# A change to a kernel

A Trainium2 kernel in raw Bass. Each change is traced through the code before it is run; then its result is given, and at the end why.

## The inputs

From the reference program:

~~~python
kernel_name = 'mk_seq_preln_d1_jaxref_r8_21dd88'
~~~

The reference program's inputs, by name, type and shape:

~~~text
L0_attn_h_t: float32 [8, 1024, 128]
L0_attn_W_DQ: float32 [128, 32]
L0_attn_b_DQ: float32 [32]
L0_attn_W_UQ: float32 [32, 1024]
L0_attn_b_UQ: float32 [1024]
L0_attn_W_DKV: float32 [128, 32]
L0_attn_b_DKV: float32 [32]
L0_attn_W_UK: float32 [32, 1024]
L0_attn_b_UK: float32 [1024]
L0_attn_W_UV: float32 [32, 1024]
L0_attn_b_UV: float32 [1024]
L0_attn_W_QR: float32 [32, 256]
L0_attn_b_QR: float32 [256]
L0_attn_W_KR: float32 [128, 32]
L0_attn_b_KR: float32 [32]
L0_attn_W_O: float32 [1024, 128]
L0_attn_b_O: float32 [128]
L0_ffn_w_gate: float32 [352, 128]
L0_ffn_w_up: float32 [352, 128]
L0_ffn_w_down: float32 [128, 352]
~~~

## The kernel

This version passes the check below. Parts that the changes do not touch are left out, as marked.

~~~python
from contextlib import ExitStack
import concourse.bass as bass
from concourse import mybir
F32 = mybir.dt.float32
F32R = mybir.dt.float32r
BF16 = mybir.dt.bfloat16
F16 = mybir.dt.float16
U32 = mybir.dt.uint32
ALU = mybir.AluOpType
ACT = mybir.ActivationFunctionType
AX = mybir.AxisListType
P = 128
# ... lines 13 to 19 left out
class Chain:
    def __init__(self, sem, per_pass):
# ... lines 22 to 27 stand in the diff
    def wait(self):
        if self.n:
            self.eng.wait_ge(self.sem, self.base + self.n)
    def link(self, ins):
        self.mark(ins)
        self.wait()
    def end(self):
        assert self.n == self.per_pass, (self.n, self.per_pass)
def mla_fp4_ffn_kernel(nc, x, W_DQ, b_DQ, W_UQ, b_UQ, W_DKV, b_DKV, W_UK, b_UK, W_UV, b_UV,
                       W_QR, b_QR, W_KR, b_KR, W_O, b_O, w_gate, w_up, w_down, out):
    B, S, D = x.shape
    DC = W_DQ.shape[1]
    DR = W_KR.shape[1]
    H = W_QR.shape[1] // DR
    DK = W_UQ.shape[1] // H
    I = w_gate.shape[0]
    LAT = DC + DR
    NT = S // P
# ... lines 46 to 53 left out
    IK = [(k, min(P, I - k)) for k in range(0, I, P)]
    NIK = len(IK)
    NB_H = I // FP4_BLOCK
# ... lines 57 to 60 left out
    with ExitStack() as ctx:
# ... lines 62 to 65 left out
        def sem(name):
            return ctx.enter_context(nc.semaphore(name))
        scores_ps = [bank(f"scores_ps{i}") for i in range(2)]
        rowmax_ps = [bank(f"rowmax_ps{i}") for i in range(2)]
        values_ps = [bank(f"values_ps{i}") for i in range(2)]
# ... lines 71 to 77 stand in the diff
        minus_half = sb("minus_half", [P, NT])
        wd = sb("wd", [P, 2 * LAT])
# ... lines 80 to 90 left out
        wdown_raw = sb("wdown_raw", [P, I])
# ... lines 92 to 100 left out
        wgu_t = sb("wgu_t", [P, 2, I])
        wdown_t = sb("wdown_t", [P, NIK, D])
        x_in = sb("x_in", [P, NT, D])
        stats = sb("stats", [P, NT, 6])
# ... lines 105 to 120 left out
        row_max = sb("row_max", [P, NT])
# ... lines 122 to 138 left out
        xq_t = sb("xq_t", [P, P])
        tanh_g = sb("tanh_g", [P, I])
        gated = sb("gated", [P, I])
        hidden = sb("hidden", [P, I])
        hq = sb("hq", [P, I])
# ... lines 144 to 146 left out
        quant_h = [sb(f"quant_h{i}", [P, n]) for i, n in enumerate((NB_H,) * 3 + (I, I))]
        x_loaded, w_loaded = sem("x_loaded"), sem("w_loaded")
        res_loaded = [sem(f"res_loaded{i}") for i in range(2)]
        out_stored = [sem(f"out_stored{i}") for i in range(2)]
        consts_ready, ident_zeroed, bias_low_moved = sem("consts_ready"), sem("ident_zeroed"), sem("bias_low_moved")
        setup_pe, setup_act, absorb_low, absorb_ready = sem("setup_pe"), sem("setup_act"), sem("absorb_low"), sem("absorb_ready")
        chain_s = Chain(sem("chain_s"), 9 * (2 * NIK + 1))
        var_ready, rstd_ready, xn_ready = sem("var_ready"), sem("rstd_ready"), sem("xn_ready")
        xn_transposed, xn_t_ready = sem("xn_transposed"), sem("xn_t_ready")
# ... lines 156 to 162 stand in the diff
        shift_ready, shift_loaded = sem("shift_ready"), sem("shift_loaded")
        scores_ready, prob_ready, prob_lo_ready = sem("scores_ready"), sem("prob_ready"), sem("prob_lo_ready")
        prob_used = [sem(f"prob_used{i}") for i in range(NRING)]
        values_used = [sem(f"values_used{i}") for i in range(2)]
        chain_h = Chain(sem("chain_h"), 2)
        ctx_transposed, ctx_t_ready = sem("ctx_transposed"), sem("ctx_t_ready")
# ... lines 169 to 178 stand in the diff
        class Quantizer:
            def __init__(self, chain, temps, src, dst):
# ... lines 181 to 188 left out
            def largest(self):
                self.chain.wait()
                self.chain.mark(nc.vector.tensor_reduce(self.max, self.src, AX.X, ALU.max, apply_absolute_value=True))
            def scales(self):
                self.chain.wait()
                self.chain.mark(nc.vector.tensor_scalar(self.scale, self.max, 1.0 / FP4_MAX, FP4_MIN_SCALE, ALU.mult, ALU.max))
            def invert(self):
                self.chain.wait()
                self.chain.mark(nc.vector.reciprocal(self.inv, self.scale))
            def divide(self):
                self.chain.wait()
                self.chain.mark(nc.vector.tensor_tensor(self.blocks(self.a), self.src, self.spread(self.inv), ALU.mult))
            def exponents(self):
                self.chain.wait()
                self.chain.mark(nc.vector.tensor_scalar(self.b.bitcast(U32), self.a.bitcast(U32), EXPONENT_BITS, None,
                                                        ALU.bitwise_and))
            def steps(self):
                self.chain.wait()
                self.chain.mark(nc.vector.tensor_scalar(self.b, self.b, 1.0, ROUND_HALF, ALU.max, ALU.mult))
            def add(self):
                self.chain.wait()
                self.chain.mark(nc.vector.scalar_tensor_tensor(out=self.a, in0=self.a, scalar=TIES_DOWN, in1=self.b,
                                                               op0=ALU.mult, op1=ALU.add))
            def subtract(self):
                self.chain.wait()
                self.chain.mark(nc.vector.tensor_tensor(self.a, self.a, self.b, ALU.subtract))
            def store(self):
                self.chain.wait()
                return nc.vector.tensor_tensor(self.dst, self.blocks(self.a), self.spread(self.scale), ALU.mult)
        def tile_of(b, h, stage):
            back = stage - 1
            bb, j = (b - 1, h - back) if h >= back else (b - 2, h - back + NT)
            return bb, j, b * H + h - NT - back
        def in_stage(b, h, stage):
            return not isinstance(b, int) or b * H + h - NT - (stage - 1) >= 0
# ... lines 224 to 233 left out
        def _(sp):
            count = [0]
            def load(dst, src):
                sp.dma_start(dst, src).then_inc(w_loaded, 16)
# ... lines 238 to 242 left out
            sp.dma_start(x_in[:, :, :], x[0].rearrange("(j p) d -> p j d", p=P)).then_inc(x_loaded, 16)
# ... lines 244 to 267 left out
            sp.dma_start(bo_row[:, :], row(b_O)).then_inc(out_stored[0], 16)
            sp.dma_start(bdkv_row[:, :], row(b_DKV)).then_inc(out_stored[1], 16)
            sp.wait_ge(absorb_low, 1)
            sp.dma_start(absorb[QK - 1:QK, :, 0, :].bitcast(F32), absorb_l[QK - 1:QK, :, :].bitcast(F32)).then_inc(bias_low_moved, 16)
            sp.dma_start(absorb[QK - 1:QK, :, 1, :].bitcast(F32), absorb_l[QK - 1:QK, :, :].bitcast(F32)).then_inc(bias_low_moved, 16)
            def load_x(b):
                sp.wait_ge(xn_ready, 2 * b)
                sp.dma_start(x_in[:, :, :], x[bass.ds(b, 1), :, :].rearrange("a (j p) d -> p (a j) d", p=P))\
                  .then_inc(x_loaded, 16)
            def load_shift(n, h):
                sp.wait_ge(shift_ready, 2 * (n + 1))
                for k, part in enumerate((shift_hi, shift_lo)):
                    sp.dma_start(q_lo[h % NQ][LAT + k:LAT + k + 1, :].bitcast(F32).rearrange("a (j s) -> a j s", s=P),
                                 part[:, :].bitcast(F32)).then_inc(shift_loaded, 16)
            def load_residual(b, j, i):
                sp.dma_start(x_res[:, j % 2, :], x[bass.ds(b, 1), j * P:(j + 1) * P, :].rearrange("a p d -> (a p) d"))\
                  .then_inc(res_loaded[j % 2], 16)
            def store(b, j, i):
                sp.wait_ge(y_ready, i + 1)
                sp.dma_start(out[bass.ds(b, 1), j * P:(j + 1) * P, :].rearrange("a p d -> (a p) d"), y[:, j % 2, :])\
                  .then_inc(out_stored[j % 2], 16)
            def batch(b, par):
                last = isinstance(b, int) and b == B - 1
                for h in range(H):
                    if in_stage(b, h, 1):
                        load_residual(*tile_of(b, h, 1))
                    if in_stage(b, h, 3):
                        store(*tile_of(b, h, 3))
                    if h == 3 and not (isinstance(b, int) and b + 2 >= B):
                        load_x(b + 2)
                    if not (last and h == H - 1):
                        load_shift(b * H + h + 1, (h + 1) % H)
# ... lines 300 to 312 stand in the diff
        def _(pool):
            pool.memset(ident[:, :], 0.0).then_inc(ident_zeroed, 1)
            pool.wait_ge(ident_zeroed, 1)
            pool.affine_select(out=ident[:, :], in_=ident[:, :], compare_op=ALU.not_equal, fill=1.0, base=0,
# ... lines 317 to 323 left out
            def batch(b, par):
                last = isinstance(b, int) and b == B - 1
                for h in range(H):
                    n = b * H + h
                    for u in range(NSTEP):
                        r = u % NRING
# ... lines 330 to 338 stand in the diff
            all_batches(pool, batch)
            for j in range(NT):
                inverse_std2((B - 1) * NT + j)
        @block.scalar
        def _(act):
# ... lines 344 to 346 left out
            for h in range(H):
                act.wait_ge(setup_pe, 2 * h + 1)
                for r in range(3):
                    nc.scalar.copy(head_t[:, r * DC:(r + 1) * DC], miscA[:, 0:DC])
                for r in range(2):
                    nc.scalar.copy(head_t[:, W3 + r:W3 + r + 1], miscA[:, DC:DC + 1])
                nc.scalar.copy(head_t[:, QK:QK + 2 * DC + 1], miscA[:, DC + 1:3 * DC + 2]).then_inc(setup_act, 1)
                act.wait_ge(setup_pe, 2 * h + 2)
                nc.scalar.mul(absorb_f[:, h, 0:DC], miscB[0:QK, 0:DC], SCALE).then_inc(setup_act, 1)
                at = h * DC % P
                nc.scalar.copy(wvo[at:at + DC, h * DC // P, :], miscB[0:DC, P:2 * P]).then_inc(setup_act, 1)
# ... lines 358 to 381 left out
            def copy_context_t(i, src):
                act.wait_ge(ctx_transposed, i + 1)
                nc.scalar.copy(context_t[:, :], src[:, 0:H * DC]).then_inc(ctx_t_ready, 1)
            def copy_xq_t(i, src):
# ... lines 386 to 392 stand in the diff
                full, m = (NIK - 1) * P, IK[-1][1]
                nc.scalar.copy(hq_t[:, 0:full], src[:, 0:full]).then_inc(hq_t_ready, 1)
                nc.scalar.copy(hq_t[0:m, full:full + P], src[0:m, full:full + P]).then_inc(hq_t_ready, 1)
            def batch(b, par):
                last = isinstance(b, int) and b == B - 1
                for h in range(H):
# ... lines 399 to 401 left out
                    for u in range(NSTEP):
# ... lines 403 to 407 left out
                            q_high(n + 2, h + 2, 1)
                        if u == 2 and in_stage(b, h, 1):
# ... lines 410 to 416 stand in the diff
                                if h == 3:
                                    keys_high(b + 1, nxt, half, misc[half])
                                if h == 4:
# ... lines 420 to 427 stand in the diff
                copy_xn_t(0, half, misc[half])
            for half in range(2):
# ... lines 430 to 436 left out
            nc.scalar.copy(wgu_t[:, 0, :], miscA[:, 0:I]).then_inc(setup_act, 1)
            nc.scalar.copy(wgu_t[:, 1, :], miscB[:, 0:I]).then_inc(setup_act, 1)
            act.wait_ge(setup_pe, 2 * H + 3)
            for t, (k, m) in enumerate(IK):
# ... lines 441 to 454 stand in the diff
                nc.vector.memset(row_sum_inv[:, half, :], 1.0).then_inc(values_used[half], 1)
            nc.vector.memset(ones_row[:, :], 1.0).then_inc(consts_ready, 1)
            nc.vector.memset(minus_half[:, :], -0.5).then_inc(consts_ready, 1)
            for r in range(2):
# ... lines 459 to 470 stand in the diff
                chain_ln.link(nc.vector.tensor_tensor(squares, stats[:, :, 2], stats[:, :, 5], ALU.add))
                nc.vector.tensor_scalar(mean[:, :], total, 0.5, None, ALU.mult)
                nc.vector.tensor_scalar(var, squares, 1.0 / D, LN_EPS, ALU.mult, ALU.add)
                chain_ln.link(nc.vector.scalar_tensor_tensor(out=between, in0=diff, scalar=0.25, in1=diff,
                                                             op0=ALU.mult, op1=ALU.mult))
                nc.vector.tensor_tensor(var_eps[:, :], var, between, ALU.add).then_inc(var_ready, 1)
                chain_ln.end()
            def normalize_x(b, half):
                dve.wait_ge(rstd_ready, b + 1)
                for j in range(half * NT // 2, (half + 1) * NT // 2):
                    ins = nc.vector.tensor_scalar(xn[:, j, :], x_in[:, j, :], mean[:, j:j + 1], rstd[:, j:j + 1],
                                                  ALU.subtract, ALU.mult)
                ins.then_inc(xn_ready, 1)
            def keys_low(b, par, half, src):
                dve.wait_ge(k_hi_ready, 6 * b + 3 * half + 3)
                nc.vector.scalar_tensor_tensor(out=keys[par][LAT:P, cols(half)], in0=src[LAT:P, :],
                                               scalar=bias_k[LAT:P, 0:1], in1=k_hi2[LAT:P, cols(half)],
                                               op0=ALU.add, op1=ALU.subtract).then_inc(k_lo_ready, 1)
            def cq_low(b, par, half, src):
                dve.wait_ge(cq_hi_ready, 2 * b + half + 1)
                rows = slice(DC, 2 * DC)
                nc.vector.scalar_tensor_tensor(out=cq[par][rows, cols(half)], in0=src[rows, :],
                                               scalar=bias_q[rows, 0:1], in1=cq[par][rows, cols(half)],
                                               op0=ALU.add, op1=ALU.subtract).then_inc(cq_ready, 1)
            def split_values(b, par):
# ... lines 496 to 504 left out
                nc.vector.tensor_tensor(lo, c_rest[:, :, :], mid, ALU.subtract).then_inc(c_ready, 1)
                chain_c.end()
            def q_low(n, h, half):
                dve.wait_ge(q_hi_ready, 2 * n + half + 1)
                nc.vector.tensor_tensor(q_lo[h % NQ][0:LAT, cols(half)], q_bank[half][0:LAT, :],
                                        q_hi[h % NQ][0:LAT, cols(half)], ALU.subtract).then_inc(q_lo_ready, 1)
# ... lines 511 to 514 left out
            def max_of_rows(n, h):
                dve.wait_ge(probe_reduced, NSTEP * (n + 1))
                nc.vector.tensor_reduce(row_max[:, :], tile_max[:, h % 2, :, :], AX.X, ALU.max).then_inc(max_ready, 1)
            def shift(n):
                dve.wait_ge(max_transposed, n + 1)
                nc.vector.tensor_scalar(shift_hi[:, :], miscA[0:NT, 0:P], -1.0, None, ALU.mult).then_inc(shift_ready, 1)
                dve.wait_ge(shift_ready, 2 * n + 1)
                nc.vector.scalar_tensor_tensor(out=shift_lo[:, :], in0=miscA[0:NT, 0:P], scalar=-1.0, in1=shift_hi[:, :],
                                               op0=ALU.mult, op1=ALU.subtract).then_inc(shift_ready, 1)
            def normalize(n, h, par, half):
# ... lines 525 to 531 left out
                nc.vector.tensor_tensor(context[par][:, 4 * half:4 * half + 4, h * DC:(h + 1) * DC], ctx_sum[:, half, :, :],
                                        row_sum_inv[:, half, :].unsqueeze(2).to_broadcast([P, 4, DC]),
                                        ALU.mult).then_inc(values_used[half], 1)
            def residual(b, j, i, src):
                dve.wait_ge(attn_out, i + 1)
                dve.wait_ge(res_loaded[j % 2], 16 * (b * (NT // 2) + j // 2 + 1))
                nc.vector.tensor_tensor(x2[:, j % NX2, :], src[:, 0:D], x_res[:, j % 2, :], ALU.add).then_inc(x2_ready, 1)
            def statistics2(j, i):
                chain_x.begin(dve, i)
                dve.wait_ge(x2_ready, i + 1)
                chain_x.mark(nc.vector.bn_stats(stats2[:, :], x2[:, j % NX2, :]))
            def aggregate2():
                chain_x.mark(nc.vector.bn_aggr(mean_var2[:, :], stats2[:, :]))
            def variance2(i):
                chain_x.wait()
                nc.vector.tensor_scalar(var_eps2[:, :], mean_var2[:, 1:2], LN_EPS, None, ALU.add).then_inc(var2_ready, 1)
            def normalize_x2(j, i):
                dve.wait_ge(rstd2_ready, i + 1)
# ... lines 550 to 563 stand in the diff
                nc.vector.tensor_tensor(y[:, j % 2, :], src[:, 0:D], x2[:, j % NX2, :], ALU.add).then_inc(y_ready, 1)
            xquant = Quantizer(chain_x, quant_x, x2n[:, :], xq[:, :])
            hquant = Quantizer(chain_h2, quant_h, hidden[:, :], hq[:, :])
            def batch(b, par):
                last = isinstance(b, int) and b == B - 1
                for h in range(H):
# ... lines 570 to 572 left out
                    s1, s2, s3 = (in_stage(b, h, k) for k in (1, 2, 3))
                    def probe_step(u):
                        ahead, k = (u + PLEAD) // NSTEP, (u + PLEAD) % NSTEP
                        if not (last and h + ahead >= H):
                            probe_max(n + ahead, h + ahead, k)
                    probe_step(0)
                    if not (last and h + 2 >= H):
# ... lines 580 to 587 stand in the diff
                    probe_step(4)
                    if not (isinstance(b, int) and b == 0 and h == 0):
                        normalize(n - 1, (h - 1) % H, par if h > 0 else nxt, 1)
# ... lines 591 to 596 stand in the diff
                            nc.vector.memset(row_max[:, :], 0.0)
                    probe_step(6)
# ... lines 599 to 646 stand in the diff
                                keys_low(b + 1, nxt, half, misc[half])
                            if h == 4:
# ... lines 649 to 677 stand in the diff
            dve.wait_ge(setup_act, 3 * H + 2)
            nc.vector.tensor_tensor(absorb_l[2 * DC:QK, :, :], absorb_f[2 * DC:QK, :, :], absorb[2 * DC:QK, :, 0, :],
                                    ALU.subtract).then_inc(absorb_low, 1)
# ... lines 681 to 693 left out
            shift(0)
            chain_s.begin(dve, 0)
            for t in range(2 * NIK + 1):
# ... lines 697 to 701 left out
                for part in (wquant.largest, wquant.scales, wquant.invert, wquant.divide, wquant.exponents,
                             wquant.steps, wquant.add, wquant.subtract):
                    part()
                chain_s.mark(wquant.store())
# ... lines 706 to 738 stand in the diff
            tr = nc.tensor.transpose
# ... lines 740 to 744 left out
            def project_keys(b, half, dst):
                pe.wait_ge(xn_t_ready, 2 * b + half + 1)
                mm(dst[:, :], wd[:, :], xn_t[:, cols(half)], start=True, stop=True).then_inc(k_projected, 1)
# ... lines 748 to 750 left out
            def project_cq(b, half, dst):
                mm(dst[0:3 * DC, :], wdq[:, :], xn_t[:, cols(half)], start=True, stop=True).then_inc(cq_projected, 1)
# ... lines 753 to 774 left out
            def turn_max(n):
                pe.wait_ge(max_ready, n + 1)
                tr(miscA[0:NT, 0:P], row_max[:, :], ident[:, :]).then_inc(max_transposed, 1)
# ... lines 778 to 788 left out
            def values(n, v, par):
# ... lines 790 to 794 left out
                for s in range(4):
                    blk = slice(s * P, (s + 1) * P)
                    mm(values_ps[half][:, s * CW:(s + 1) * CW], prob_hi[:, r, blk], cval[par][:, t, 0:CW],
                       start=(t == 0 and s == 0), stop=False, skip_group_check=True)
                    last = mm(values_ps[half][:, s * CW + DC:(s + 1) * CW], prob_lo[:, r, blk], cval[par][:, t, DC:CW],
                              start=False, stop=(t == NT - 1), skip_group_check=True)
                last.then_inc(prob_used[r], 1)
            def turn_context(b, j, par, dst):
                pe.wait_ge(values_used[j // 4], (b + 1) * H + 1)
                for k in range(2):
                    last = tr(dst[:, k * P:(k + 1) * P], context[par][:, j, k * P:(k + 1) * P], ident[:, :])
                last.then_inc(ctx_transposed, 1)
            def attention_out(i, dst):
                pe.wait_ge(ctx_t_ready, i + 1)
                for k in range(2):
                    mm(dst[:, 0:D], context_t[:, k * P:(k + 1) * P], wvo[:, k, :], start=(k == 0), stop=False)
                mm(dst[:, 0:D], ones_row[:, :], bias_row[:, :], start=False, stop=True).then_inc(attn_out, 1)
            def turn_xq(i, dst):
                pe.wait_ge(xq_ready, i + 1)
# ... lines 814 to 820 stand in the diff
                for t, (k, m) in enumerate(IK):
                    last = tr(dst[0:m, t * P:(t + 1) * P], hq[:, k:k + m], ident[:, :])
                last.then_inc(hq_transposed, 1)
            def down_out(i, dst):
                pe.wait_ge(hq_t_ready, 2 * (i + 1))
                for t, (k, m) in enumerate(IK):
                    last = mm(dst[:, 0:D], hq_t[0:m, t * P:(t + 1) * P], wdown_t[0:m, t, :],
                              start=(t == 0), stop=(t == NIK - 1))
                last.then_inc(down, 1)
            def batch(b, par):
                last = isinstance(b, int) and b == B - 1
                for h in range(H):
# ... lines 833 to 835 left out
                    s1, s2, s3 = (in_stage(b, h, k) for k in (1, 2, 3))
                    for u in range(NSTEP):
                        score(n, h, u, par)
# ... lines 839 to 849 stand in the diff
                            elif s1:
                                pe.wait_ge(xq_t_ready, i)
                            if s1:
                                turn_context(b - 1, h, nxt, STEADY[0])
                        if u == 4 and s1:
                            if not (last and h + 2 >= H):
                                q_read(n + 2, 1)
                            attention_out(i, STEADY[1])
# ... lines 858 to 870 stand in the diff
                                for half in range(2):
# ... lines 872 to 877 left out
                        if u == 12:
# ... lines 879 to 887 left out
                            if not (last and h + 1 >= H):
# ... lines 889 to 899 stand in the diff
                                project_q((h + 3) % H, 0, par if h + 3 < H else nxt)
# ... lines 901 to 909 left out
            mm(scores_ps[1][:, 0:DC], ones_row[:, :], bdkv_row[:, :], start=True, stop=True)
            for h in range(H):
# ... lines 912 to 914 left out
                tr(miscA[:, 0:W], wuq[:, hc], ident[0:W, 0:W])
                tr(miscA[:, W:W + DC], wuk[:, hc], ident[0:DC, 0:DC])
                tr(miscA[:, W + DC:2 * W + DC], wuv[:, hc], ident[0:W, 0:W]).then_inc(setup_pe, 1)
# ... lines 918 to 922 left out
            mm(scores_ps[0][0:1, 0:D], ones_row[:, 0:1], bo_row[:, :], start=False, stop=True).then_inc(setup_pe, 1)
# ... lines 924 to 949 left out
            pe.wait_ge(chain_s.sem, chain_s.per_pass)
# ... lines 951 to 960 left out
            all_batches(pe, batch)
# ... lines 962 to 985 stand in the diff
_OUTS = [((8, 1024, 128), 'float32')]
# ... lines 987 to 1004 left out
~~~

## The check

Each version is built for the chip and then run in the instruction-level simulator with its race detector on. The run must end, and the outputs must be finite and agree with the reference within bounds. A version can fail by a data race, a semaphore race, a deadlock, NaN or inf, wrong values, a read of memory that it has not written, or a refusal by the build. The simulator fills memory that was never written with NaN and refuses most reads of bytes that still belong to an earlier tile.

## Change 1, to the kernel above

~~~diff
--- before.py
+++ after.py
@@ -22,6 +22,8 @@
         self.sem, self.per_pass = sem, per_pass
     def begin(self, eng, index):
         self.eng, self.base, self.n = eng, index * self.per_pass, 0
+    def resume(self, eng, index, n):
+        self.eng, self.base, self.n = eng, index * self.per_pass, n
     def mark(self, ins):
         self.n += 1
         ins.then_inc(self.sem, 1)
@@ -71,7 +73,7 @@
         miscA, miscB = bank("miscA"), bank("miscB")
         misc = [miscA, miscB]
         q_bank = [miscB, miscA]
-        STEADY = (miscB, miscA, miscB, miscB, miscA, miscA, miscA)
+        STEADY = (miscB, miscA, miscB, miscB, miscA, miscB, miscA)
         TAIL = (rowmax_ps[0], rowmax_ps[1], scores_ps[0], miscB, miscA, scores_ps[1], values_ps[0])
         ident = sb("ident", [P, P])
         ones_row = sb("ones_row", [1, P])
@@ -156,7 +158,7 @@
         k_projected, k_hi_ready, k_lo_ready = sem("k_projected"), sem("k_hi_ready"), sem("k_lo_ready")
         cq_projected, cq_hi_ready, cq_ready = sem("cq_projected"), sem("cq_hi_ready"), sem("cq_ready")
         c_projected, c_ready = sem("c_projected"), sem("c_ready")
-        chain_ln, chain_c = Chain(sem("chain_ln"), 3), Chain(sem("chain_c"), 4)
+        chain_ln, chain_c = Chain(sem("chain_ln"), 4), Chain(sem("chain_c"), 4)
         q_projected, q_hi_ready, q_lo_ready = sem("q_projected"), sem("q_hi_ready"), sem("q_lo_ready")
         probe_ready, probe_reduced = sem("probe_ready"), sem("probe_reduced")
         max_ready, max_transposed = sem("max_ready"), sem("max_transposed")
@@ -169,10 +171,11 @@
         attn_out, x2_ready = sem("attn_out"), sem("x2_ready")
         var2_ready, rstd2_ready = sem("var2_ready"), sem("rstd2_ready")
         xq_ready, xq_transposed, xq_t_ready = sem("xq_ready"), sem("xq_transposed"), sem("xq_t_ready")
-        gate_up, tanh_ready, gate_up_used, hq_ready = sem("gate_up"), sem("tanh_ready"), sem("gate_up_used"), sem("hq_ready")
+        gate_up, tanh_ready, gated_ready = sem("gate_up"), sem("tanh_ready"), sem("gated_ready")
+        hidden_ready, hq_ready = sem("hidden_ready"), sem("hq_ready")
         hq_transposed, hq_t_ready = sem("hq_transposed"), sem("hq_t_ready")
         down, y_ready = sem("down"), sem("y_ready")
-        chain_x, chain_h2 = Chain(sem("chain_x"), 11), Chain(sem("chain_h2"), 9)
+        chain_x, chain_h2 = Chain(sem("chain_x"), 11), Chain(sem("chain_h2"), 8)
         N_LOADS = 29
         def cols(half):
             return slice(half * HALF, (half + 1) * HALF)
@@ -300,13 +303,14 @@
             load_x(1)
             load_shift(0, 0)
             all_batches(sp, batch)
+            for k in range(2):
+                load_residual(B - 1, k, (B - 1) * NT + k)
             for k in range(NT + 2):
-                n = B * NT + k
-                if k < NT:
-                    if k >= 2:
-                        sp.wait_ge(x2_ready, n - NT - 1)
-                    load_residual(B - 1, k, n - NT)
-                store((n - NT - 2) // NT, (n - NT - 2) % NT, n - NT - 2)
+                i = (B - 1) * NT + k
+                if k + 2 < NT:
+                    sp.wait_ge(x2_ready, i + 1)
+                    load_residual(B - 1, k + 2, i + 2)
+                store((i - 2) // NT, (i - 2) % NT, i - 2)
             for r in range(2):
                 sp.wait_ge(out_stored[r], 16 * (B * NT // 2 + 1))
         @block.gpsimd
@@ -330,9 +334,9 @@
                         pool.wait_ge(prob_ready, NSTEP * n + u + 1)
                         pool.tensor_tensor(prob_lo[:, r, :], prob[:, r, :], prob_hi[:, r, :], ALU.subtract)\
                             .then_inc(prob_lo_ready, 1)
-                        if u == 5 and in_stage(b, h, 1):
+                        if u == 6 and in_stage(b, h, 1):
                             inverse_std2(n - NT)
-                        if u == 5 and h == 0 and not last:
+                        if u == 10 and h == 0 and not last:
                             inverse_std(b + 1)
             pool.wait_ge(consts_ready, 9)
             inverse_std(0)
@@ -386,7 +390,7 @@
                 act.wait_ge(xq_transposed, i + 1)
                 nc.scalar.copy(xq_t[:, :], src[:, 0:P]).then_inc(xq_t_ready, 1)
             def tanh(i, src):
-                act.wait_ge(gate_up, i + 1)
+                act.wait_ge(gate_up, 2 * i + 1)
                 nc.scalar.activation(tanh_g[:, :], src[:, 0:I], ACT.Tanh, scale=0.5).then_inc(tanh_ready, 1)
             def copy_hq_t(i, src):
                 act.wait_ge(hq_transposed, i + 1)
@@ -410,7 +414,9 @@
                             copy_context_t(i, STEADY[0])
                         if u == 6 and in_stage(b, h, 2):
                             tanh(i - 1, STEADY[3])
-                        if u == 9 and not last:
+                        if u == 9 and in_stage(b, h, 3):
+                            copy_hq_t(i - 2, STEADY[5])
+                        if u == 10 and not last:
                             if h in (1, 2):
                                 copy_xn_t(b + 1, h - 1, miscA)
                             for half in range(2):
@@ -420,8 +426,6 @@
                                     cq_high(b + 1, nxt, half, misc[half])
                         if u == 13 and in_stage(b, h, 1):
                             copy_xq_t(i, STEADY[2])
-                        if u == 15 and in_stage(b, h, 2):
-                            copy_hq_t(i - 1, STEADY[5])
                         if u == 15 and not (last and h + 3 >= H):
                             q_high(n + 3, h + 3, 0)
             for half in range(2):
@@ -441,14 +445,16 @@
                 nc.scalar.copy(wdown_t[0:m, t, :], scores_ps[0][0:m, t * P:(t + 1) * P]).then_inc(setup_act, 1)
             q_high(2, 2, 0)
             all_batches(act, batch)
-            for k in range(NT + 1):
+            copy_context_t((B - 1) * NT, TAIL[0])
+            for k in range(NT + 2):
                 i = (B - 1) * NT + k
-                if k < NT:
-                    copy_context_t(i, TAIL[0])
-                tanh(i - 1, TAIL[3])
+                if k < NT + 1:
+                    tanh(i - 1, TAIL[3])
+                if k + 1 < NT:
+                    copy_context_t(i + 1, TAIL[0])
+                copy_hq_t(i - 2, TAIL[5])
                 if k < NT:
                     copy_xq_t(i, TAIL[2])
-                copy_hq_t(i - 1, TAIL[5])
         @block.vector
         def _(dve):
             for half in range(2):
@@ -459,12 +465,18 @@
                 nc.vector.memset(keys_one[r][LAT:LAT + 2, :].bitcast(F32), 1.0).then_inc(consts_ready, 1)
                 nc.vector.memset(cq[r][3 * DC:QK, :].bitcast(F32), 1.0).then_inc(consts_ready, 1)
                 nc.vector.memset(cval[r][:, :, 3 * DC:CW], 1.0).then_inc(consts_ready, 1)
+            def row_statistics(b, half):
+                chain_ln.begin(dve, b)
+                chain_ln.n = half
+                if half == 0:
+                    dve.wait_ge(x_loaded, 16 * (b + 1))
+                for j in range(half * NT // 2, (half + 1) * NT // 2):
+                    ins = nc.vector.bn_stats(stats[:, j, :], x_in[:, j, :])
+                chain_ln.mark(ins)
             def statistics(b):
                 chain_ln.begin(dve, b)
-                dve.wait_ge(x_loaded, 16 * (b + 1))
-                for j in range(NT):
-                    ins = nc.vector.bn_stats(stats[:, j, :], x_in[:, j, :])
-                chain_ln.link(ins)
+                chain_ln.n = 2
+                chain_ln.wait()
                 total, diff, squares, var, between = (ln_tmp[:, k, :] for k in range(5))
                 nc.vector.tensor_tensor(total, stats[:, :, 1], stats[:, :, 4], ALU.add)
                 nc.vector.tensor_tensor(diff, stats[:, :, 1], stats[:, :, 4], ALU.subtract)
@@ -550,14 +562,18 @@
                 chain_x.mark(nc.vector.tensor_scalar(x2n[:, :], x2[:, j % NX2, :], mean_var2[:, 0:1], rstd2[:, 0:1],
                                                      ALU.subtract, ALU.mult))
             def gate(i, gate_ps):
+                dve.wait_ge(tanh_ready, i + 1)
+                nc.vector.scalar_tensor_tensor(out=gated[:, :], in0=tanh_g[:, :], scalar=1.0,
+                                               in1=gate_ps[:, 0:I], op0=ALU.add, op1=ALU.mult).then_inc(gated_ready, 1)
+            def up(i, up_ps):
+                dve.wait_ge(gate_up, 2 * (i + 1))
+                dve.wait_ge(gated_ready, i + 1)
+                nc.vector.scalar_tensor_tensor(out=hidden[:, :], in0=gated[:, :], scalar=0.5, in1=up_ps[:, 0:I],
+                                               op0=ALU.mult, op1=ALU.mult).then_inc(hidden_ready, 1)
+            def largest_hidden(i):
                 chain_h2.begin(dve, i)
-                dve.wait_ge(tanh_ready, i + 1)
-                chain_h2.mark(nc.vector.scalar_tensor_tensor(out=gated[:, :], in0=tanh_g[:, :], scalar=1.0,
-                                                             in1=gate_ps[:, 0:I], op0=ALU.add, op1=ALU.mult))
-            def up(up_ps):
-                chain_h2.wait()
-                nc.vector.scalar_tensor_tensor(out=hidden[:, :], in0=gated[:, :], scalar=0.5, in1=up_ps[:, 0:I],
-                                               op0=ALU.mult, op1=ALU.mult).then_inc(gate_up_used, 1)
+                dve.wait_ge(hidden_ready, i + 1)
+                hquant.largest()
             def add_out(b, j, i, src):
                 dve.wait_ge(down, i + 1)
                 dve.wait_ge(out_stored[j % 2], 16 * (b * (NT // 2) + j // 2 + 1))
@@ -580,8 +596,15 @@
                         q_low(n + 2, h + 2, 0)
                     probe_step(1)
                     if s3:
-                        add_out(*tile_of(b, h, 3), STEADY[6])
+                        chain_h2.resume(dve, i - 2, 3)
+                        hquant.divide()
                     probe_step(2)
+                    if s3:
+                        hquant.exponents()
+                    if h == 0 and not last:
+                        row_statistics(b + 1, 0)
+                    if s3:
+                        hquant.steps()
                     probe_step(3)
                     if not (last and h + 2 >= H):
                         q_low(n + 2, h + 2, 1)
@@ -591,6 +614,9 @@
                     probe_step(5)
                     if s1:
                         residual(*tile_of(b, h, 1), STEADY[1])
+                    if s3:
+                        hquant.add()
+                    if s1:
                         statistics2(h, i)
                         chain_x.wait()
                         if last and h == H - 1:
@@ -599,48 +625,34 @@
                     if s1:
                         aggregate2()
                     if h == 0 and not last:
-                        statistics(b + 1)
+                        row_statistics(b + 1, 1)
+                    if s3:
+                        hquant.subtract()
                     if s1:
                         variance2(i)
                     probe_step(7)
+                    if s3:
+                        hquant.store().then_inc(hq_ready, 1)
+                        chain_h2.end()
+                    probe_step(8)
                     if s2:
                         gate(i - 1, STEADY[3])
                     if s1:
                         normalize_x2(h, i)
+                    probe_step(9)
                     if s2:
-                        up(STEADY[4])
+                        up(i - 1, STEADY[4])
                     if s1:
                         xquant.largest()
-                    probe_step(8)
-                    if s2:
-                        dve.wait_ge(gate_up_used, i)
-                        hquant.largest()
+                    if h == 0 and not last:
+                        statistics(b + 1)
+                    probe_step(10)
                     if s1:
                         xquant.scales()
-                    if s2:
-                        hquant.scales()
-                    if s1:
-                        xquant.invert()
                     if h in (1, 2) and not last:
                         normalize_x(b + 1, h - 1)
-                    probe_step(9)
-                    if s2:
-                        hquant.invert()
-                    if s1:
-                        xquant.divide()
-                    if s2:
-                        hquant.divide()
-                    if s1:
-                        xquant.exponents()
-                    probe_step(10)
-                    if s2:
-                        hquant.exponents()
-                    if s1:
-                        xquant.steps()
-                    if s2:
-                        hquant.steps()
-                    if s1:
-                        xquant.add()
+                    if s1:
+                        xquant.invert()
                     if not last:
                         for half in range(2):
                             if h == 3:
@@ -649,29 +661,40 @@
                                 cq_low(b + 1, nxt, half, misc[half])
                         if h == 5:
                             split_values(b + 1, nxt)
+                    if s1:
+                        xquant.divide()
                     probe_step(11)
+                    if s1:
+                        xquant.exponents()
                     if not (last and h + 1 >= H):
                         max_of_rows(n + 1, h + 1)
-                    if s2:
-                        hquant.add()
+                    if s1:
+                        xquant.steps()
+                    probe_step(12)
+                    if s1:
+                        xquant.add()
+                    if not (last and h + 1 >= H):
+                        shift(n + 1)
                     if s1:
                         xquant.subtract()
-                    probe_step(12)
-                    if s2:
-                        hquant.subtract()
+                    probe_step(13)
                     if s1:
                         xquant.store().then_inc(xq_ready, 1)
                         chain_x.end()
-                    if not (last and h + 1 >= H):
-                        shift(n + 1)
-                    probe_step(13)
-                    if s2:
-                        hquant.store().then_inc(hq_ready, 1)
-                        chain_h2.end()
                     normalize(n, h, par, 0)
                     probe_step(14)
+                    if s2:
+                        largest_hidden(i - 1)
                     probe_step(15)
+                    if s2:
+                        hquant.scales()
+                    if s3:
+                        add_out(*tile_of(b, h, 3), STEADY[6])
+                    if s2:
+                        hquant.invert()
             dve.wait_ge(consts_ready, 9)
+            row_statistics(0, 0)
+            row_statistics(0, 1)
             statistics(0)
             normalize_x(0, 0)
             normalize_x(0, 1)
@@ -706,33 +729,63 @@
             chain_s.end()
             all_batches(dve, batch)
             normalize(B * H - 1, H - 1, 1, 1)
+            def front(k):
+                residual(B - 1, k, (B - 1) * NT + k, TAIL[1])
+                statistics2(k, (B - 1) * NT + k)
+                chain_x.wait()
+            front(0)
+            nc.vector.memset(row_max[:, :], 0.0)
+            aggregate2()
+            variance2((B - 1) * NT)
             for k in range(NT + 2):
                 i = (B - 1) * NT + k
                 s1, s2 = k < NT, k < NT + 1
-                add_out((i - 2) // NT, (i - 2) % NT, i - 2, TAIL[6])
                 if s1:
-                    residual(B - 1, k, i, TAIL[1])
-                    statistics2(k, i)
-                    chain_x.wait()
-                    aggregate2()
-                    variance2(i)
+                    normalize_x2(k, i)
+                chain_h2.resume(dve, i - 2, 3)
+                hquant.divide()
+                if s1:
+                    xquant.largest()
+                hquant.exponents()
+                if s1:
+                    xquant.scales()
+                hquant.steps()
+                if s1:
+                    xquant.invert()
+                hquant.add()
+                if s1:
+                    xquant.divide()
+                hquant.subtract()
+                if s1:
+                    xquant.exponents()
+                hquant.store().then_inc(hq_ready, 1)
+                chain_h2.end()
+                if s1:
+                    xquant.steps()
                 if s2:
                     gate(i - 1, TAIL[3])
                 if s1:
-                    normalize_x2(k, i)
+                    xquant.add()
                 if s2:
-                    up(TAIL[4])
-                    dve.wait_ge(gate_up_used, i)
-                for part in ("largest", "scales", "invert", "divide", "exponents", "steps", "add", "subtract"):
-                    for quant, on in ((xquant, s1), (hquant, s2)):
-                        if on:
-                            {"largest": quant.largest, "scales": quant.scales, "invert": quant.invert,
-                             "divide": quant.divide, "exponents": quant.exponents, "steps": quant.steps,
-                             "add": quant.add, "subtract": quant.subtract}[part]()
+                    up(i - 1, TAIL[4])
+                if s1:
+                    xquant.subtract()
+                if s2:
+                    largest_hidden(i - 1)
                 if s1:
                     xquant.store().then_inc(xq_ready, 1)
+                    chain_x.end()
                 if s2:
-                    hquant.store().then_inc(hq_ready, 1)
+                    hquant.scales()
+                if k + 1 < NT:
+                    front(k + 1)
+                if s2:
+                    hquant.invert()
+                if k + 1 < NT:
+                    aggregate2()
+                add_out((i - 2) // NT, (i - 2) % NT, i - 2, TAIL[6])
+                if k + 1 < NT:
+                    variance2(i + 1)
         @block.tensor
         def _(pe):
             mm = nc.tensor.matmul
@@ -814,7 +867,7 @@
                 tr(dst[:, 0:P], xq[:, :], ident[:, :]).then_inc(xq_transposed, 1)
             def gate_and_up(i, gate_dst, up_dst):
                 pe.wait_ge(xq_t_ready, i + 1)
-                mm(gate_dst[:, 0:I], xq_t[:, :], wgu_t[:, 0, :], start=True, stop=True)
+                mm(gate_dst[:, 0:I], xq_t[:, :], wgu_t[:, 0, :], start=True, stop=True).then_inc(gate_up, 1)
                 mm(up_dst[:, 0:I], xq_t[:, :], wgu_t[:, 1, :], start=True, stop=True).then_inc(gate_up, 1)
             def turn_hq(i, dst):
                 pe.wait_ge(hq_ready, i + 1)
@@ -839,11 +892,9 @@
                         ahead, k = (u + PLEAD) // NSTEP, (u + PLEAD) % NSTEP
                         if not (last and h + ahead >= H):
                             probe(n + ahead, (h + ahead) % H, k, par if h + ahead < H else nxt)
-                        if u == 0 and s3:
-                            down_out(i - 2, STEADY[6])
                         if u == 2:
-                            if s3:
-                                pe.wait_ge(y_ready, i - 1)
+                            if in_stage(b, h, 4):
+                                pe.wait_ge(y_ready, i - 2)
                             if not (last and h + 2 >= H):
                                 project_q((h + 2) % H, 1, par if h + 2 < H else nxt)
                                 q_read(n + 2, 0)
@@ -858,13 +909,18 @@
                         if u == 6 and s2:
                             pe.wait_ge(x2_ready, i + 1)
                             gate_and_up(i - 1, STEADY[3], STEADY[4])
-                        if u == 9:
+                        if u == 9 and s3:
+                            pe.wait_ge(gated_ready, i)
+                            turn_hq(i - 2, STEADY[5])
+                        if u == 10:
                             if s2:
-                                pe.wait_ge(gate_up_used, i)
+                                pe.wait_ge(hidden_ready, i)
                             elif s1:
                                 pe.wait_ge(x2_ready, i + 1)
                             elif not last:
                                 q_read(n + 2, 1)
+                            if s3:
+                                pe.wait_ge(hq_t_ready, 2 * (i - 1))
                             if not last:
                                 if h in (1, 2):
                                     transpose_xn(b + 1, h - 1, miscA)
@@ -889,11 +945,12 @@
                                 turn_max(n + 1)
                         if u == 13 and s1:
                             turn_xq(i, STEADY[2])
-                        if u == 15:
+                        if u == 14:
                             if not (last and h + 1 >= H):
                                 pe.wait_ge(shift_ready, 2 * (n + 2))
-                            if s2:
-                                turn_hq(i - 1, STEADY[5])
+                            if s3:
+                                down_out(i - 2, STEADY[6])
+                        if u == 15:
                             if not (last and h + 3 >= H):
                                 if s1:
                                     pe.wait_ge(xq_t_ready, i + 1)
@@ -962,24 +1019,22 @@
             for u in range(LAG):
                 values(B * H - 1, NSTEP - LAG + u, 1)
             pe.wait_ge(values_used[0], B * H + 1)
+            turn_context(B - 1, 0, 1, TAIL[0])
+            attention_out((B - 1) * NT, TAIL[1])
             for k in range(NT + 2):
                 i = (B - 1) * NT + k
-                s1, s2 = k < NT, k < NT + 1
-                if k > 0:
-                    pe.wait_ge(y_ready, i - 2)
+                pe.wait_ge(y_ready, i - 2)
+                if k < NT + 1:
+                    pe.wait_ge(hidden_ready, i - 1)
+                    gate_and_up(i - 1, TAIL[3], TAIL[4])
+                if k + 1 < NT:
+                    turn_context(B - 1, k + 1, 1, TAIL[0])
+                    pe.wait_ge(x2_ready, i + 1)
+                    attention_out(i + 1, TAIL[1])
+                turn_hq(i - 2, TAIL[5])
+                if k < NT:
+                    turn_xq(i, TAIL[2])
                 down_out(i - 2, TAIL[6])
-                if s1:
-                    turn_context(B - 1, k, 1, TAIL[0])
-                    if k > 0:
-                        pe.wait_ge(x2_ready, i)
-                    attention_out(i, TAIL[1])
-                if s2:
-                    pe.wait_ge(gate_up_used, i - 1)
-                    gate_and_up(i - 1, TAIL[3], TAIL[4])
-                if s1:
-                    turn_xq(i, TAIL[2])
-                if s2:
-                    turn_hq(i - 1, TAIL[5])
 _INS = ['h_t', 'W_DQ', 'b_DQ', 'W_UQ', 'b_UQ', 'W_DKV', 'b_DKV', 'W_UK', 'b_UK', 'W_UV', 'b_UV', 'W_QR', 'b_QR',
         'W_KR', 'b_KR', 'W_O', 'b_O']
 _INS = [f'L0_attn_{n}' for n in _INS] + ['L0_ffn_w_gate', 'L0_ffn_w_up', 'L0_ffn_w_down']
~~~

### Trace

Step 1. Hunks in order.
- `Chain.resume` sets base and n. `STEADY[5]` (hq transpose) goes miscA to miscB. `chain_ln` goes 3 to 4, `chain_h2` 9 to 8.
- `gate_up_used` is replaced by `gated_ready` and `hidden_ready`. `gate_up` now counts two per tile.
- SP tail: two residual loads come first, then load k+2 and store i-2.
- Pool: `inverse_std2` moves u 5 to 6, `inverse_std` 5 to 10.
- ACT: `tanh` waits 2i+1, `copy_hq_t(i-2)` moves to u 9 under stage 3, batch copies move to u 10, and the tail is reordered.
- DVE: `statistics` is split. The hidden quantizer spans two iterations, `add_out` moves to the end, and the tail is pipelined.
- PE: `down_out` moves to u 14 and `turn_hq` to u 9. Waits on y_ready, gated_ready, hidden_ready and hq_t_ready change. The tail is reordered.

Step 2. Do the chain counts close? For `chain_ln`, `row_statistics` sets n=0 or 1 and marks, giving 1 and 2. `statistics` sets n=2, waits base+2, and links squares (3) and between (4), so `end` sees 4. For b=0 the waits are 2, 3, 4; for b=1 they are 6, 7, 8. For `chain_h2`, largest, scales and invert give 1 to 3. `resume(dve, i - 2, 3)` then lets divide wait base+3, and divide through subtract give 8. `store` waits base+8 and increments hq_ready only. For tile 0 the marks are 1..8; tile 1 starts from base 8. `chain_x` still has 11: stats, aggr, normalize, then eight quantizer parts from largest to subtract. All asserts hold.

Step 3. Does resuming a chain mix tiles? In iteration i, tile i-2 finishes after `probe_step(7)`, and `largest_hidden(i - 1)` begins after `probe_step(14)`. So the marks reach the semaphore in tile order. `hidden` of tile i-1 is written by `up` after probe 9, later than `divide` of tile i-2 on the same queue, and is read in the next iteration before the next `up`. Scale is overwritten at probe 15, after the earlier `store` read it. No crossing appears.

Step 4. miscB on PE in a middle iteration: `turn_context` at u 2, gate at u 6, `turn_hq` at u 9, `turn_xq` at u 13, q half 0 at u 15. Can `turn_hq` strike a reader? `pe.wait_ge(gated_ready, i)` is reached only by `gate(i-1)`, which itself waits `tanh_ready`, so both readers are done. After it, `pe.wait_ge(hq_t_ready, 2 * (i - 1))` equals both copies of tile i-2, 2*((i-2)+1). u 15 waits `xq_t_ready, i + 1`. When i=1, stage 3 is off and hidden_ready >= 1 stands in.

Step 5. miscA: q half 1 at u 2, attention at u 4, up at u 6, batch work at u 10, `turn_max` at u 12, `down_out` at u 14. The up bank is released by `hidden_ready, i`. Before `down_out` stands `shift_ready, 2 * (n + 2)`, the second increment of `shift(n+1)`. In the last head no turn_max exists, so hidden_ready suffices. The next iteration's u 2 waits `y_ready, i - 2` with the new i, meaning tile i-3's `add_out` is done, exactly the tile last written. i=3 waits 1, and stage 4 is first on there. Nothing at u 15 or u 0 uses miscA in the printed lines. No bank is shared at once.

Step 6. Are there cycles? `gate` comes after `probe_step(8)`, and PE emits that probe at u 8, before blocking at u 9. `tanh` needs the gate matmul at u 6. `up` follows probe 9 and is preceded by `normalize_x2`, which needs Pool at u 6; Pool needs prob step 6 and `var2_ready`, raised by `variance2(i)`, which DVE issues before `normalize_x2`. PE blocks at u 10 having issued probe 10. Pool at u 10, h 0 waits on `statistics(b+1)`, which follows `up` and needs nothing from Pool beyond u 6. `normalize_x` follows probe 10, issued before PE's transposes at u 10. `add_out` follows probe 15 and needs `down_out` at u 14, which comes first. No loop is found.

Step 7. SP: `store` of tile i-2 now waits for the end of DVE's iteration, and `load_shift(n+1)` queues behind it. Does DVE's end need that shift? It needs probe 15 and `down`. The printed probes precede the u 15 work. The score wait lies in left-out lines but can concern n+1 only after head n. `shift(n+1)` overwriting shift_hi waits max_transposed(n+1), behind head n's first scores on PE. The shift_loaded wait itself is not printed.

Step 8. Residual slots: `load_residual(i)` follows `store(i-3)`, whose y_ready came after `residual(i-1)`, so slot i-2 is free. In the tail, loads 0 and 1 follow the last steady store, which waits past residual of tile (B-1)*NT-1. Load k+2 waits `x2_ready, i + 1`, the read of tile k in that slot. y slots stay guarded by out_stored.

Step 9. x2 lifetime: formerly `add_out(i-2)` preceded `residual(i)`; now `residual` comes at probe 5 and `add_out` at probe 15, so three tiles are live. With `j % NX2`, two slots would put tile i on tile i-2, giving wrong values. Three would clash at j=6 against the next j=0. Four is clean. The value of NX2 is left out. The other rings of depth two, x_res and y, are written as literal `% 2`, which leaves a different depth likely but unproved. This remains open.

Step 10. tanh_g: gate(i-2) precedes `residual(i)`, and PE u 6 waits `x2_ready, i + 1`. hq: the store of tile i-2 comes after `add_out(i-3)`, which waited on down, hence on the transpose. hq_t: the copy at u 9 waits a transpose issued behind the previous down_out; the tensor engine page gives MATMULs program-order completion. gated: `up` waits gated_ready, and a semaphore is one of the cures that the VectorE page names for a read after write.

Step 11. Tail, k=0, i=(B-1)*NT. PE does context and attention of tile i, waits y_ready i-2 (tile i-3 was added in the last steady iteration), hidden_ready i-1, then gates tile i-1. ACT order is ctx i, tanh i-1, ctx i+1, hq i-2, xq i, matching PE. DVE runs normalize, hidden finish, gate, up, xq store, largest, `front(k+1)`, add_out. `front(k+1)` needs attention i+1, for which PE waits x2_ready i+1, already given by `front(k)`. `down_out` follows `turn_xq(i)`, whose store precedes `add_out`. A middle trip repeats this. k=NT does gate of tile B*NT-1; k=NT+1 finishes it and adds it. Banks: values_ps[0] is freed by y_ready at loop top, rowmax_ps[1] by x2_ready, scores_ps[1] by the preceding down_out's hq_t wait, scores_ps[0] by gate_and_up's xq_t wait.

Step 12. `gate_up`: 2i+1 is the gate matmul and 2(i+1) the up matmul, one producer in order. tanh reads miscB while PE writes miscA, different banks. In the tail, `variance2(i+1)` rewrites var_eps2 after `normalize_x2(i)` waited for rstd2, and Pool writes rstd2 only after that variance. The row_max memset follows its last reader. Operands are unchanged in kind.

Step 13. Weighing: every printed wait closes. The riskiest new access is `turn_hq` into miscB, closed by `pe.wait_ge(gated_ready, i)`. The one open matter is the depth NX2; too small a value would give wrong values. The forecast is a pass.

Verdict before the run: it passes the check (chance of passing: 77 in 100).

### Result

The version passed the check.

## Why change 1 passed

A near version failed with a data race:

~~~text
PsumBankConflict: PSUM bank conflict (core 0): PE WRITE(miscA) and the earlier DVE READ(miscA) both use PSUM bank 6, partitions 0-31, and nothing orders them: the earlier instruction is DVE instruction #512 and engine PE is only synchronized with DVE instructions through #509.
[cut]
~~~

From that version to this one:

~~~diff
--- before.py
+++ after.py
@@ -74,5 +74,5 @@
         misc = [miscA, miscB]
         q_bank = [miscB, miscA]
-        STEADY = (miscB, miscA, miscB, miscB, miscA, miscA, miscA)
+        STEADY = (miscB, miscA, miscB, miscB, miscA, miscB, miscA)
         TAIL = (rowmax_ps[0], rowmax_ps[1], scores_ps[0], miscB, miscA, scores_ps[1], values_ps[0])
         ident = sb("ident", [P, P])
@@ -304,11 +304,12 @@
             load_shift(0, 0)
             all_batches(sp, batch)
+            for k in range(2):
+                load_residual(B - 1, k, (B - 1) * NT + k)
             for k in range(NT + 2):
-                n = B * NT + k
-                if k < NT:
-                    if k >= 2:
-                        sp.wait_ge(x2_ready, n - NT - 1)
-                    load_residual(B - 1, k, n - NT)
-                store((n - NT - 2) // NT, (n - NT - 2) % NT, n - NT - 2)
+                i = (B - 1) * NT + k
+                if k + 2 < NT:
+                    sp.wait_ge(x2_ready, i + 1)
+                    load_residual(B - 1, k + 2, i + 2)
+                store((i - 2) // NT, (i - 2) % NT, i - 2)
             for r in range(2):
                 sp.wait_ge(out_stored[r], 16 * (B * NT // 2 + 1))
~~~

In a steady iteration `gate_and_up(i - 1, STEADY[3], STEADY[4])` puts gate in `miscB` and up in `miscA`. DVE runs `gate` before `up`. PE reaches `turn_hq(i - 2, STEADY[5])` after `pe.wait_ge(gated_ready, i)`; the `hq_ready` wait inside it is met by tile i-2's `store`, which DVE issues before `gate`. The `gated_ready` wait proves that `gate` has read `miscB`, and through `tanh_ready` that ACT has too. It says nothing about `up`, still due to read `miscA`; `pe.wait_ge(hidden_ready, i)` stands one step later, at u 10. So behind this wait alone the transpose is not safe with `STEADY[5]` as `miscA`; it is safe with `miscB`, which this version has.

The near version kept `miscA` there. Its message names a PE write and an earlier DVE read of `miscA`, unordered, with PE synchronized only through #509. Likely #509 is `gate` and #512 is `up`: `normalize_x2` and one probe reduction stand between them, assuming waits take no id. The message does not name these instructions.

The message gives the rule: accesses to one bank and the same partitions by two engines must be ordered. The PSUM skill page states it per bank and quadrant as a hardware rule. In the kernel before the change the transpose came at u 15, behind `pe.wait_ge(gate_up_used, i)`, which `up` itself raises, and `hq_ready`, raised after `up`, so `up` had finished with `miscA`.

The second hunk, in the SP tail, does not touch this fault. It mends another one: in the old order the load of tile k+1 queues behind `store(i-2)`, which waits for `add_out`, and DVE issues `add_out` only after `front(k + 1)`, which needs that load. By the code this is a deadlock; the message shown does not report it.

The trace in hindsight. The forecast was right. Step 4 decided it: `gated_ready` covers both readers of `miscB`, and step 13 named that access as the riskiest. Step 8 is false at one trip: "`load_residual(i)` follows `store(i-3)`" does not hold for i=2, since stage 3 first runs at i=2 and no store of tile -1 exists; there `load_shift`, waiting on `shift_ready` from `shift(n+1)` issued after the residual, frees the slot. Step 4 leaves out one use of `miscB`: the batch work at u 10 takes `misc[half]`, so in heads 3 and 4 its half 1 is `miscB`; `pe.wait_ge(hq_t_ready, 2 * (i - 1))` stands before it. Step 11 lists the tail's xq store before largest, but the code issues `largest_hidden(i - 1)` first; no wait turns on that order. Step 9 rested on the left-out `NX2`. Its "three tiles are live" fits the steady loop, while in the tail `front(k+1)` precedes `add_out`, so four are live. The pass settles for the simulator that `NX2` suffices. Step 7 left the `shift_loaded` wait unseen; the pass shows no race there.

To carry over. When a PSUM write is moved earlier behind a narrower semaphore, list the last reader of each bank it could use and check that the awaited increment comes after that reader, not after a neighbouring read of another bank.
